# Pacing of the indirect-DMA scatter of token rows into the routed-expert slots (Pool queue, `experts`)

A Trainium2 kernel in raw Bass, reviewed for correctness before it was run.

## The reference

~~~python
import numpy as np
import jax
import jax.numpy as jnp
def _softmax(x, axis=-1):
    return jax.nn.softmax(x, axis=axis)
def _gelu(x):
    return jax.nn.gelu(x, approximate=True)
def _silu(x):
    return jax.nn.silu(x)
def _sigmoid(x):
    return jax.nn.sigmoid(x)
def _layernorm(x, axis=-1, eps=1e-05):
    m = jnp.mean(x, axis=axis, keepdims=True)
    v = jnp.var(x, axis=axis, keepdims=True)
    return (x - m) / jnp.sqrt(v + eps)
def _scatter_add(tgt, idx, src, axis=0):
    return tgt.at[idx].add(src)
def _segment_sum(src, seg, n):
    return jax.ops.segment_sum(src, seg, n)
kernel_name = 'mk_recurrent_d1_jaxref_r8_866521'
def setup_inputs(seed: int=0):
    np.random.seed(seed)
    _w = jnp.asarray
    def _L0_attn_setup():
        import jax, jax.numpy as jnp
        import numpy as np
        B, N, C = (32, 64, 128)
        H = 16
        D = C // H
        MAX_SEQ = 64
        BASE = 10000.0
        def _rope_tables(n, d):
            position = jnp.arange(n, dtype=jnp.float32)[:, None]
            div_term = jnp.exp(jnp.arange(0, d, 2, dtype=jnp.float32) * (-np.log(BASE) / d))
            ang = position * div_term
            return (jnp.sin(ang), jnp.cos(ang))
        def _apply_rope(x, sin, cos):
            x1 = x[..., ::2]
            x2 = x[..., 1::2]
            out = jnp.stack([x1 * cos - x2 * sin, x1 * sin + x2 * cos], axis=-1)
            return out.reshape(*x.shape[:-1], -1)
        key = jax.random.key(seed)
        k1, k2, k3, k4, k5 = jax.random.split(key, 5)
        s = 0.02
        return {'x': jax.random.normal(k1, (B, N, C), dtype=jnp.float32), 'w_qkv': jax.random.normal(k2, (3 * C, C), dtype=jnp.float32) * s, 'b_qkv': jax.random.normal(k3, (3 * C,), dtype=jnp.float32) * s, 'w_lepe': jax.random.normal(k4, (C, 1, 3), dtype=jnp.float32) * s, 'b_lepe': jax.random.normal(k5, (C,), dtype=jnp.float32) * s}
    _L0_attn_in = _L0_attn_setup()
    def _L0_ffn_setup():
        import jax, jax.numpy as jnp
        import numpy as np
        B, T, C = (2, 128, 128)
        H = 512
        E_R, E_S, K = (8, 2, 2)
        def _rmsnorm(x, g):
            eps = jnp.finfo(x.dtype).eps
            return x * jax.lax.rsqrt(jnp.mean(x * x, axis=-1, keepdims=True) + eps) * g
        def _experts_mlp(x, g, W1, b1, W2, b2):
            xn = _rmsnorm(x, g)
            h = jnp.einsum('btc,ech->bteh', xn, W1) + b1
            h = jax.nn.gelu(h, approximate=False)
            return jnp.einsum('bteh,ehc->btec', h, W2) + b2
        key = jax.random.key(seed)
        ks = jax.random.split(key, 12)
        s = 0.02
        return {'u': jax.random.normal(ks[0], (B, T, C), dtype=jnp.float32), 'g_shared': jnp.ones((C,), jnp.float32), 'W1_s': jax.random.normal(ks[1], (E_S, C, H), jnp.float32) * s, 'b1_s': jax.random.normal(ks[2], (E_S, H), jnp.float32) * s, 'W2_s': jax.random.normal(ks[3], (E_S, H, C), jnp.float32) * s, 'b2_s': jax.random.normal(ks[4], (E_S, C), jnp.float32) * s, 'g_routed': jnp.ones((C,), jnp.float32), 'W1_r': jax.random.normal(ks[5], (E_R, C, H), jnp.float32) * s, 'b1_r': jax.random.normal(ks[6], (E_R, H), jnp.float32) * s, 'W2_r': jax.random.normal(ks[7], (E_R, H, C), jnp.float32) * s, 'b2_r': jax.random.normal(ks[8], (E_R, C), jnp.float32) * s, 'centroids': jax.random.normal(ks[9], (C, E_R), jnp.float32) * s}
    _L0_ffn_in = _L0_ffn_setup()
    _d = {'L0_attn_x': _L0_attn_in['x'], 'L0_attn_w_qkv': _L0_attn_in['w_qkv'], 'L0_attn_b_qkv': _L0_attn_in['b_qkv'], 'L0_attn_w_lepe': _L0_attn_in['w_lepe'], 'L0_attn_b_lepe': _L0_attn_in['b_lepe'], 'L0_ffn_g_shared': _L0_ffn_in['g_shared'], 'L0_ffn_W1_s': _L0_ffn_in['W1_s'], 'L0_ffn_b1_s': _L0_ffn_in['b1_s'], 'L0_ffn_W2_s': _L0_ffn_in['W2_s'], 'L0_ffn_b2_s': _L0_ffn_in['b2_s'], 'L0_ffn_g_routed': _L0_ffn_in['g_routed'], 'L0_ffn_W1_r': _L0_ffn_in['W1_r'], 'L0_ffn_b1_r': _L0_ffn_in['b1_r'], 'L0_ffn_W2_r': _L0_ffn_in['W2_r'], 'L0_ffn_b2_r': _L0_ffn_in['b2_r'], 'L0_ffn_centroids': _L0_ffn_in['centroids']}
    _x0 = _d['L0_attn_x']
    _d['L0_attn_x'] = jax.random.normal(jax.random.fold_in(jax.random.key(seed), 1), (4, 1024, 128), dtype=_x0.dtype)
    del _x0
    return _d
def reference(L0_attn_x, L0_attn_w_qkv, L0_attn_b_qkv, L0_attn_w_lepe, L0_attn_b_lepe, L0_ffn_g_shared, L0_ffn_W1_s, L0_ffn_b1_s, L0_ffn_W2_s, L0_ffn_b2_s, L0_ffn_g_routed, L0_ffn_W1_r, L0_ffn_b1_r, L0_ffn_W2_r, L0_ffn_b2_r, L0_ffn_centroids):
    def _L0_attn_ref(x, w_qkv, b_qkv, w_lepe, b_lepe):
        import jax, jax.numpy as jnp
        import numpy as np
        B, N, C = (32, 64, 128)
        H = 16
        D = C // H
        MAX_SEQ = 64
        BASE = 10000.0
        def _rope_tables(n, d):
            position = jnp.arange(n, dtype=jnp.float32)[:, None]
            div_term = jnp.exp(jnp.arange(0, d, 2, dtype=jnp.float32) * (-np.log(BASE) / d))
            ang = position * div_term
            return (jnp.sin(ang), jnp.cos(ang))
        def _apply_rope(x, sin, cos):
            x1 = x[..., ::2]
            x2 = x[..., 1::2]
            out = jnp.stack([x1 * cos - x2 * sin, x1 * sin + x2 * cos], axis=-1)
            return out.reshape(*x.shape[:-1], -1)
        b, n, c = x.shape
        scale = 1.0 / np.sqrt(D)
        sin, cos = _rope_tables(n, D)
        qkv = (x @ w_qkv.T + b_qkv).reshape(b, n, 3, H, D).transpose(2, 0, 3, 1, 4)
        q, k, v = (qkv[0], qkv[1], qkv[2])
        q = jax.nn.elu(q) + 1.0
        k = jax.nn.elu(k) + 1.0
        q = _apply_rope(q, sin, cos)
        k = _apply_rope(k, sin, cos)
        attn = jnp.einsum('bhnd,bhmd->bhnm', q, k) * scale
        attn = jax.nn.softmax(attn, axis=-1)
        attn_out = jnp.einsum('bhnm,bhmd->bhnd', attn, v)
        attn_out = attn_out.transpose(0, 2, 1, 3).reshape(b, n, c)
        v_conv = v.transpose(0, 2, 1, 3).reshape(b, n, c).transpose(0, 2, 1)
        lepe = jax.lax.conv_general_dilated(v_conv, w_lepe, window_strides=(1,), padding=((1, 1),), dimension_numbers=('NCH', 'OIH', 'NCH'), feature_group_count=c) + b_lepe[None, :, None]
        lepe = lepe.transpose(0, 2, 1)
        return attn_out + lepe
    def _L0_ffn_ref(u, g_shared, W1_s, b1_s, W2_s, b2_s, g_routed, W1_r, b1_r, W2_r, b2_r, centroids):
        import jax, jax.numpy as jnp
        import numpy as np
        B, T, C = (2, 128, 128)
        H = 512
        E_R, E_S, K = (8, 2, 2)
        def _rmsnorm(x, g):
            eps = jnp.finfo(x.dtype).eps
            return x * jax.lax.rsqrt(jnp.mean(x * x, axis=-1, keepdims=True) + eps) * g
        def _experts_mlp(x, g, W1, b1, W2, b2):
            xn = _rmsnorm(x, g)
            h = jnp.einsum('btc,ech->bteh', xn, W1) + b1
            h = jax.nn.gelu(h, approximate=False)
            return jnp.einsum('bteh,ehc->btec', h, W2) + b2
        h_s = _experts_mlp(u, g_shared, W1_s, b1_s, W2_s, b2_s).sum(axis=-2)
        scores = jax.nn.sigmoid(u @ centroids)
        gpk, i_topk = jax.lax.top_k(scores, K)
        gk = gpk / scores.sum(axis=-1, keepdims=True)
        routed_all = _experts_mlp(u, g_routed, W1_r, b1_r, W2_r, b2_r)
        routed_topk = jnp.take_along_axis(routed_all, i_topk[..., None], axis=2)
        h_r = (gk[..., None] * routed_topk).sum(axis=-2)
        return u + h_s + h_r
    x = L0_attn_x
    xn = _layernorm(x, axis=-1)
    s = _L0_attn_ref(xn, L0_attn_w_qkv, L0_attn_b_qkv, L0_attn_w_lepe, L0_attn_b_lepe)
    g = _silu(_L0_ffn_ref(xn, L0_ffn_g_shared, L0_ffn_W1_s, L0_ffn_b1_s, L0_ffn_W2_s, L0_ffn_b2_s, L0_ffn_g_routed, L0_ffn_W1_r, L0_ffn_b1_r, L0_ffn_W2_r, L0_ffn_b2_r, L0_ffn_centroids))
    x = x + s * g
    return x
_drawn_inputs = setup_inputs
def setup_inputs(seed=0):
    import zlib
    import numpy as np
    out = dict(_drawn_inputs(seed))
    spreads = {'L0_ffn_g_shared': (1.0, 0.6), 'L0_ffn_g_routed': (1.0, 0.6)}
    factors = {'L0_attn_w_qkv': 7.412,
     'L0_attn_b_qkv': 4.515,
     'L0_attn_w_lepe': 8.0,
     'L0_attn_b_lepe': 4.616,
     'L0_ffn_W1_s': 8.0,
     'L0_ffn_b1_s': 8.0,
     'L0_ffn_W2_s': 8.0,
     'L0_ffn_b2_s': 21.422,
     'L0_ffn_W1_r': 8.0,
     'L0_ffn_b1_r': 35.344,
     'L0_ffn_W2_r': 8.0,
     'L0_ffn_b2_r': 64.0,
     'L0_ffn_centroids': 8.0}
    for name, (base, spread) in spreads.items():
        noise = np.random.default_rng([zlib.crc32(name.encode()), seed]).standard_normal(out[name].shape)
        drawn = base * np.exp(spread * noise) if base else spread * noise
        out[name] = jnp.asarray(drawn.astype(out[name].dtype))
    for name, factor in factors.items():
        out[name] = (out[name] * factor).astype(out[name].dtype)
    return out
~~~

## The kernel before

This version passed the check below.

Parts that the change does not touch are left out, as marked.

~~~python
import concourse.bass as bass
from concourse import mybir
from contextlib import ExitStack
P = 128
C = 128
B, T = 4, 1024
NTOK = B * T
TILES = NTOK // P
BT = T // P
H, D = 16, 8
HG, J = 4, 4
GF = J * D
HID = 512
HT = HID // P
ES, ER = 2, 8
E = ES + ER
TOPK = 2
ROUTED = TOPK * NTOK // 512 + ER - 1
CH = 512
NCH = NTOK // CH
CT = CH // P
B1_AT, B2_AT = HID, HID + HT
W2_ROW = HID + HT + C
SCALE = float(D) ** -0.5
LN_EPS = 1e-5
RMS_EPS = 1.1920929e-07
F32 = mybir.dt.float32
F32R = mybir.dt.float32r
ALU = mybir.AluOpType
ACT = mybir.ActivationFunctionType
AX = mybir.AxisListType
# ... lines 32 to 52 left out
def prologue(nc, keep, ffn, io, psum, ahead):
    QT = BT
    STEPS = 6
    ZERO = ROUTED * C
    with ExitStack() as ctx:
        def sb(name, shape, dt=F32):
            return ctx.enter_context(nc.sbuf_tensor(name, shape, dt))
        def sem(name):
            return ctx.enter_context(nc.semaphore(name))
# ... lines 62 to 134 left out
        @block.gpsimd
        def _(pool):
            nc.gpsimd.memset(zero[:, :], 0.0).then_inc(zero_ok, 1)
        @block.vector
# ... lines 139 to 187 left out
        def _(act):
            act.wait_ge(const_in, 16 * 4)
            for b in range(B):
# ... lines 191 to 199 left out
                for h in range(2):
                    act.wait_ge(xnT_full, 2 * b + h + 1)
                    nc.scalar.activation(xnT[:, b * T + h * CH:b * T + (h + 1) * CH], tr_n[h][:, :],
                                         ACT.Copy).then_inc(xnT_out, 1)
                for h in range(2 if b < B - 1 else 0):
                    act.wait_ge(xrT_full, 2 * b + h + 1)
                    nc.scalar.activation(ffn["xrh"][:, b * T + h * CH:b * T + (h + 1) * CH], tr_r[h][:, :],
                                         ACT.Copy, scale=gains[:, 0:1]).then_inc(xr_hi, 1)
                if b == 1:
                    act.wait_ge(w1_ld, 16)
                    for e in range(ES):
                        nc.scalar.activation(ffn["w1h"][:, e, :], w1_in[:, e, :], ACT.Copy).then_inc(w1_hi, 1)
            act.wait_ge(xr_ok, TILES)
            act.wait_ge(logit_ok, 1)
            nc.scalar.activation(ffn["th"][:, :, :], logit[:, 0:TILES * ER].rearrange("p (t e) -> p t e", e=ER),
                                 ACT.Tanh, scale=0.5).then_inc(th_ok, 1)
            act.wait_ge(th_ok, 1)
        @block.tensor
        def _(pe):
            pe.wait_ge(const_in, 16 * 4)
            for b in range(B):
                for h in range(2):
                    pe.wait_ge(xn_ok, QT * b + 4 * (h + 1))
                    if b > 0:
                        pe.wait_ge(xnT_out, 2 * (b - 1) + h + 1)
                    for k in range(4):
                        last = nc.tensor.transpose(tr_n[h][:, k * P:(k + 1) * P], acc[:, b * QT + 4 * h + k, :],
                                                   ident[:, :])
                    last.then_inc(xnT_full, 1)
                for h in range(2 if b < B - 1 else 0):
                    pe.wait_ge(xr_ok, QT * b + 4 * (h + 1))
                    if b > 0:
                        pe.wait_ge(xrT_out, 2 * (b - 1) + h + 1)
                    for k in range(4):
                        last = nc.tensor.transpose(tr_r[h][:, k * P:(k + 1) * P], xr_all[:, b * QT + 4 * h + k, :],
                                                   ident[:, :])
                    last.then_inc(xrT_full, 1)
                for t in range(b * BT, (b + 1) * BT):
                    if t % BT % CT == 0:
                        pe.wait_ge(xnT_out, 2 * b + t % BT // CT + 1)
                    last = nc.tensor.matmul(logit[:, t * ER:(t + 1) * ER], xnT[:, t * P:(t + 1) * P], cent[:, :],
                                            start=True, stop=True)
            last.then_inc(logit_ok, 1)
def experts(nc, keep, ffn, io, psum, ahead):
    SHARED = NCH
    UNITS = SHARED + ROUTED
    LAG = 2
    HB = 3
    COUNT_AT, CONV_AT, TURN_AT, REST_AT = 3, 0, 5, 6
    CONV_IN = {3: 0, 4: 1, 5: 2, 7: 3}
    SPARE, DEEP = 2, 3
    with ExitStack() as ctx:
        def sb(name, shape, dt=F32):
            return ctx.enter_context(nc.sbuf_tensor(name, shape, dt))
        def sem(name):
            return ctx.enter_context(nc.semaphore(name))
        hidden = [sb(f"hidden{i}", [P, CH]) for i in range(HB)]
        w_raw = [sb(f"w_raw{i}", [P, HID]) for i in range(DEEP)]
        w_hi = [sb(f"w_hi{i}", [P, HID], F32R) for i in range(SPARE)]
        w_lo = [sb(f"w_lo{i}", [P, HID], F32R) for i in range(SPARE)]
        w_2 = [sb(f"w_2{i}", [P, W2_ROW]) for i in range(DEEP)]
        x_tok = [sb(f"x_tok{i}", [P, CT, C]) for i in range(DEEP)]
        x_hi = [sb(f"x_hi{i}", [P, CH], F32R) for i in range(SPARE)]
        x_lo = [sb(f"x_lo{i}", [P, CH], F32R) for i in range(SPARE)]
        y_tok = ffn["y_tok"]
        b2_sum = sb("b2_sum", [P, C])
        warm = sb("warm", [P, 1])
        lying = y_tok[0][:, :, :].rearrange("p t c -> p (t c)")
        v_rows, lepe = ffn["v_rows"], ffn["lepe"]
        score = ffn["spare"][0].rearrange("p (t e) -> p t e", e=ER)
        left = ffn["spare"][1].rearrange("p (t e) -> p t e", e=ER)
        hit = ffn["spare"][2].rearrange("p (t e) -> p t e", e=ER)
        pick = [ffn["spare"][4 + i].rearrange("p (t e) -> p t e", e=ER) for i in range(TOPK)]
        both = sb("both", [P, TILES, ER])
        part = ffn["spare"][3].rearrange("p (t e) -> p t e", e=ER)
        best = sb("best", [P, TILES])
        total = sb("total", [P, TILES])
        rtotal = sb("rtotal", [P, TILES])
        of_tile = ffn["spare"][7].rearrange("p (e t) -> p e t", t=TILES)
        running = ffn["spare"][8].rearrange("p (e t) -> p e t", t=TILES)
        upto = sb("upto", [P, ER])
        count = sb("count", [P, ER])
        over = sb("over", [P, ER, BT])
        blocks = sb("blocks", [P, ER])
        blocks_upto = sb("blocks_upto", [P, ER])
        moved = sb("moved", [P, ER])
        past = sb("past", [P, ROUTED, ER])
        which = sb("which", [P, ROUTED])
        slot = ffn["spare"][6].rearrange("p (t e) -> p t e", e=ER)
        slot_f = [sb(f"slot_f{i}", [P, TILES]) for i in range(TOPK)]
        nil = sb("nil", [P, TILES * ER])
        hid_ps = psum[0:HB]
        y_ps = psum[HB:HB + 2]
        aux = [psum[5], psum[6]]
        passed = sem("f_passed")
        route = sem("f_route")
        both_ok = sem("f_both_ok")
        rank_full = sem("f_rank_full")
        listed = sem("f_listed")
        placed = sem("f_placed")
        ready = sem("f_ready")
        moved_in = [sem(f"f_moved_in{i}") for i in range(TOPK)]
        x_in = [sem(f"f_x_in{i}") for i in range(DEEP)]
        w1_in = [sem(f"f_w1_in{i}") for i in range(DEEP)]
        w2_in = [sem(f"f_w2_in{i}") for i in range(DEEP)]
        aux_full = sem("f_aux_full")
        x_hi_ok = sem("f_x_hi_ok")
        x_lo_ok = sem("f_x_lo_ok")
        w_hi_ok = sem("f_w_hi_ok")
        w_lo_ok = sem("f_w_lo_ok")
        hid_full = sem("f_hid_full")
        gelu_ok = sem("f_gelu_ok")
        down_ok = sem("f_down_ok")
        y_out = sem("f_y_out")
        y_st = ffn["y_st"]
        v_full = sem("f_v_full")
        warm_ok = sem("f_warm_ok")
        rest_full = sem("f_rest_full")
        rest_hi = sem("f_rest_hi")
        rest_ok = sem("f_rest_ok")
        lying_ok = sem("f_lying_ok")
        stood_full = sem("f_stood_full")
        v_ok = sem("f_v_ok")
        conv_own = sem("f_conv_own")
        conv_ok = sem("f_conv_ok")
        turn_full = sem("f_turn_full")
        turn_ok = sem("f_turn_ok")
        ident, xnT, acc, lep = keep["ident"], keep["xnT"], keep["acc"], keep["lep"]
        wv, cols = ffn["wv"], ffn["cols"]
        block = ctx.enter_context(nc.Block())
        def of(u):
            return ES * HT if u < SHARED else HT
        def hids_before(u):
            return ES * HT * min(u, SHARED) + HT * max(0, u - SHARED)
        def steps():
            return [(u, q) for u in range(UNITS) for q in range(of(u))]
        def rest_of(h):
            return slice(NTOK - T + h * CH, NTOK - T + (h + 1) * CH)
        def next_at(u, q):
            return SHARED - 1 <= u < UNITS - 1 and q == (of(u) - 1 if u < SHARED else of(u) - 3)
        def batch_at(u, q, at):
            return CONV_IN.get(u) if q == at else None
        @block.sync
        def _(sp):
            x_v = io["slots"].rearrange("(k t p) c -> k p t c", p=P, t=CT)
            y_v = io["answers"].rearrange("(k t p) c -> k p t c", p=P, t=CT)
            e_now = [None] * DEEP
            def load_first(k):
                i = k % DEEP
                e_now[i] = sp.value_load(keep["expert"][0:1, k:k + 1], min_val=0, max_val=ER - 1)
                if k >= DEEP:
                    sp.wait_ge(x_lo_ok, k - DEEP + 1)
                    sp.wait_ge(w_lo_ok, k - DEEP + 1)
                sp.dma_start(w_raw[i][:, :], io["w1"][:, bass.ds(e_now[i] + ES, 1), :].rearrange("p a n -> p (a n)"))\
                  .then_inc(w1_in[i], 16)
                if k == 0:
                    for j in range(TOPK):
                        sp.wait_ge(moved_in[j], 16 * TILES)
                sp.dma_start(x_tok[i][:, :, :], x_v[k, :, :, :]).then_inc(x_in[i], 16)
            def load_second(k):
                i = k % DEEP
                if k >= DEEP:
                    sp.wait_ge(down_ok, hids_before(SHARED + k - DEEP + 1))
                    sp.wait_ge(y_out, SHARED + k - DEEP + 1)
                sp.dma_start(w_2[i][:, :], io["w2"][:, bass.ds(e_now[i] + ES, 1), :].rearrange("p a n -> p (a n)"))\
                  .then_inc(w2_in[i], 16)
            def store(k):
                sp.wait_ge(y_out, SHARED + k + 1)
                sp.dma_start(y_v[k, :, :, :], y_tok[k % SPARE][:, :, :]).then_inc(y_st[k % SPARE], 16)
            sp.wait_ge(listed, 1)
            for k in range(ROUTED + DEEP):
                if k < ROUTED:
                    load_first(k)
                if 1 <= k <= ROUTED:
                    load_second(k - 1)
                if k >= DEEP:
                    store(k - DEEP)
                ahead.sync(sp, k)
        @block.gpsimd
        def _(pool):
            for k in range(TOPK):
                pool.wait_ge(placed, k + 1)
                for t in range(TILES):
                    nc.gpsimd.indirect_dma_start(out=io["slots"], out_offset=bass.IndirectOffsetOnAxis(
                        ap=keep["slot"][:, k, t:t + 1], axis=0), in_=ffn["xr_all"][:, t, :], in_offset=None)\
                      .then_inc(moved_in[k], 16)
                    if t % 8 == 7:
                        pool.wait_ge(moved_in[k], 16 * (t + 1))
            pool.wait_ge(hid_full, hids_before(SHARED))
            pool.wait_ge(turn_full, 2 * B)
            ahead.gpsimd(pool)
        @block.tensor
        def _(pe):
            pe.sem_inc(passed, 1)
            def prepare(k):
                pe.wait_ge(x_in[k % DEEP], 16 * (k // DEEP + 1))
                if k == 0:
                    pe.wait_ge(turn_ok, 2 * B)
                else:
                    pe.wait_ge(x_lo_ok, k)
                for t in range(CT):
                    last = nc.tensor.transpose(aux[0][:, t * P:(t + 1) * P], x_tok[k % DEEP][:, t, :],
                                               ident[:, :])
                last.then_inc(aux_full, 1)
            def up(u, q):
                n = hids_before(u) + q
                bank = hid_ps[n % HB]
                if n >= HB:
                    pe.wait_ge(gelu_ok, n - HB + 1)
                if u < SHARED:
                    e, m = q // HT, slice(q % HT * P, (q % HT + 1) * P)
                    toks = slice(u * CH, (u + 1) * CH)
                    wh, wl, xh, xl = (ffn["w1h"][:, e, m], ffn["w1l"][:, e, m],
                                      ffn["xrh"][:, toks], ffn["xrl"][:, toks])
                else:
                    k = u - SHARED
                    i, m = k % SPARE, slice(q * P, (q + 1) * P)
                    if q == 0:
                        pe.wait_ge(x_hi_ok, k + 1)
                        pe.wait_ge(x_lo_ok, k + 1)
                        pe.wait_ge(w_hi_ok, k + 1)
                        pe.wait_ge(w_lo_ok, k + 1)
                    wh, wl, xh, xl = w_hi[i][:, m], w_lo[i][:, m], x_hi[i][:, :], x_lo[i][:, :]
                nc.tensor.matmul(bank[:, :], wh, xh, start=True, stop=False)
                nc.tensor.matmul(bank[:, :], wh, xl, start=False, stop=False)
                nc.tensor.matmul(bank[:, :], wl, xh, start=False, stop=True).then_inc(hid_full, 1)
            def down(u, q):
                n = hids_before(u) + q
                bank = y_ps[u % 2]
                if q == 0:
                    if u >= 2:
                        pe.wait_ge(y_out, u - 1)
                    if u >= SHARED:
                        k = u - SHARED
                        pe.wait_ge(w2_in[k % DEEP], 16 * (k // DEEP + 1))
                if u < SHARED:
                    w2 = ffn["w2s"][:, q // HT, q % HT * P:(q % HT + 1) * P]
                else:
                    w2 = w_2[(u - SHARED) % DEEP][:, q * P:(q + 1) * P]
                pe.wait_ge(gelu_ok, n + 1)
                if u < SHARED:
                    nc.tensor.matmul(bank[:, :], w2, hidden[n % HB][:, :], start=q == 0, stop=q == of(u) - 1)\
                      .then_inc(down_ok, 1)
                    return
                for t in range(CT):
                    last = nc.tensor.matmul(bank[:, t * P:(t + 1) * P], hidden[n % HB][:, t * P:(t + 1) * P], w2,
                                            start=q == 0 and t == 0, stop=q == of(u) - 1, skip_group_check=True)
                last.then_inc(down_ok, 1)
            def stand(u):
                pe.wait_ge(lying_ok, u + 1)
                for t in range(CT):
                    last = nc.tensor.transpose(y_ps[u % 2][:, t * P:(t + 1) * P], lying[:, t * P:(t + 1) * P],
                                               ident[:, :])
                last.then_inc(stood_full, 1)
            def count():
                pe.wait_ge(both_ok, 1)
                flat = both[:, :, :].rearrange("p t e -> p (t e)")
                for i, lhs in enumerate(("before", "ones")):
                    nc.tensor.matmul(aux[i][:, 0:TILES * ER], ffn[lhs][:, :], flat, start=True, stop=True)\
                      .then_inc(rank_full, 1)
            def rest():
                pe.wait_ge(placed, 1)
                for h in range(2):
                    for t in range(CT):
                        last = nc.tensor.transpose(aux[h][:, t * P:(t + 1) * P],
                                                   ffn["xr_all"][:, TILES - BT + h * CT + t, :], ident[:, :])
                    last.then_inc(rest_full, 1)
            def v_product(b):
                if b == 0:
                    pe.wait_ge(rest_ok, 2)
                if b > 0:
                    pe.wait_ge(turn_ok, 2 * b)
                for h in range(2):
                    nc.tensor.matmul(aux[h][:, :], wv[:, :], xnT[:, b * T + h * CH:b * T + (h + 1) * CH],
                                     start=True, stop=True).then_inc(v_full, 1)
            def turn(b):
                pe.wait_ge(conv_ok, b + 1)
                pe.wait_ge(v_ok, 2 * b + 2)
                for h in range(2):
                    for t in range(CT):
                        last = nc.tensor.transpose(aux[h][:, t * P:(t + 1) * P],
                                                   lepe[:, (h * CT + t) * P:(h * CT + t + 1) * P], ident[:, :])
                    last.then_inc(turn_full, 1)
            order = steps()
            for i in range(len(order) + LAG):
                if i < len(order):
                    u, q = order[i]
                    up(u, q)
                    if u == 0 and q == COUNT_AT:
                        count()
                    if u == 1 and q == REST_AT:
                        rest()
                    if 1 <= u <= SHARED and q == LAG + 1:
                        stand(u - 1)
                    if batch_at(u, q, CONV_AT) is not None:
                        v_product(CONV_IN[u])
                    if batch_at(u, q, TURN_AT) is not None:
                        turn(CONV_IN[u])
                    if next_at(u, q):
                        prepare(u + 1 - SHARED)
                if i >= LAG:
                    down(*order[i - LAG])
                if i < len(order) and u >= SHARED:
                    ahead.tensor(pe, u - SHARED, q)
        @block.scalar
        def _(act):
            order = steps()
            def split(k):
                i = k % SPARE
                act.wait_ge(w1_in[k % DEEP], 16 * (k // DEEP + 1))
                if k >= SPARE:
                    act.wait_ge(hid_full, hids_before(SHARED + k - SPARE + 1))
                nc.scalar.activation(w_hi[i][:, :], w_raw[k % DEEP][:, :], ACT.Copy).then_inc(w_hi_ok, 1)
                act.wait_ge(aux_full, k + 1)
                nc.scalar.activation(x_hi[i][:, :], aux[0][:, :], ACT.Copy,
                                     scale=ffn["gain_r"][:, 0:1]).then_inc(x_hi_ok, 1)
            for n, (u, q) in enumerate(order):
                if u < SHARED:
                    bias = ffn["w2s"][:, q // HT, B1_AT + q % HT:B1_AT + q % HT + 1]
                else:
                    k = u - SHARED
                    bias = w_2[k % DEEP][:, B1_AT + q:B1_AT + q + 1]
                    if q == 0:
                        act.wait_ge(w2_in[k % DEEP], 16 * (k // DEEP + 1))
                act.wait_ge(hid_full, n + 1)
                if n >= HB:
                    act.wait_ge(down_ok, n - HB + 1)
                nc.scalar.activation(hidden[n % HB][:, :], hid_ps[n % HB][:, :], ACT.Gelu, bias=bias)\
                  .then_inc(gelu_ok, 1)
                if u == 1 and q == REST_AT + 1:
                    for h in range(2):
                        act.wait_ge(rest_full, h + 1)
                        nc.scalar.activation(ffn["xrh"][:, rest_of(h)], aux[h][:, :], ACT.Copy,
                                             scale=ffn["gains"][:, 0:1]).then_inc(rest_hi, 1)
                if 1 <= u <= SHARED and q == LAG:
                    act.wait_ge(down_ok, hids_before(u))
                    if u > 1:
                        act.wait_ge(stood_full, u - 1)
                    nc.scalar.activation(lying[:, :], y_ps[(u - 1) % 2][:, :], ACT.Copy).then_inc(lying_ok, 1)
                if batch_at(u, q, CONV_AT + 1) is not None:
                    b = CONV_IN[u]
                    for h in range(2):
                        act.wait_ge(v_full, 2 * b + h + 1)
                        if b > 0:
                            act.wait_ge(conv_ok, b)
                        nc.scalar.activation(v_rows[:, h * CH:(h + 1) * CH], aux[h][:, :],
                                             ACT.Identity, bias=cols[:, 4:5]).then_inc(v_ok, 1)
                if u >= SHARED:
                    ahead.scalar(act, u - SHARED, q)
                if next_at(u, q):
                    split(u + 1 - SHARED)
            nc.scalar.activation(warm[:, :], ffn["gain_r"][:, :], ACT.Exp).then_inc(warm_ok, 1)
            act.wait_ge(warm_ok, 1)
        @block.vector
        def _(dve):
            nc.vector.memset(nil[:, :], 0.0).then_inc(ready, 1)
            dve.wait_ge(ready, 1)
            def over_experts(m):
                return m.rearrange("p (t a) -> p t a", a=1).broadcast_to([P, TILES, ER])
            r = Chain(dve, route)
            def step(ins):
# ... lines 561 to 564 left out
            for k in range(TOPK):
                src = score if k == 0 else left
                step(nc.vector.reduce_max(best[:, :], src[:, :, :], axis=AX.X))
                step(nc.vector.tensor_tensor(hit[:, :, :], src[:, :, :], over_experts(best[:, :]), ALU.is_ge))
# ... lines 569 to 576 left out
            by_expert = "p (t e) -> p e t"
            step(nc.vector.tensor_copy(of_tile[:, :, :], aux[1][:, 0:TILES * ER].rearrange(by_expert, e=ER)))
            step(nc.vector.tensor_tensor_scan(running[:, :, :].rearrange("p e t -> p (e t)"),
                                              of_tile[:, :, :].rearrange("p e t -> p (e t)"),
                                              nil[:, :], 0.0, ALU.add, ALU.add))
            step(nc.vector.tensor_copy(upto[:, :], running[:, :, TILES - 1]))
            r.did(nc.vector.tensor_copy(count[:, 0:1], upto[:, 0:1]))
            step(nc.vector.tensor_tensor(count[:, 1:ER], upto[:, 1:ER], upto[:, 0:ER - 1], ALU.subtract))
# ... lines 585 to 595 left out
            step(nc.vector.tensor_tensor(running[:, :, :], running[:, :, :],
                                         moved[:, :].rearrange("p (e a) -> p e a", a=1)
                                         .broadcast_to([P, ER, TILES]), ALU.add))
            step(nc.vector.tensor_tensor(slot[:, :, :],
                                         aux[0][:, 0:TILES * ER].rearrange("p (t e) -> p t e", e=ER),
                                         running[:, :, :].rearrange("p e t -> p t e"), ALU.add))
            for k in range(TOPK):
# ... lines 603 to 625 left out
            def output(u):
                if u < SHARED:
                    dve.wait_ge(stood_full, u + 1)
                else:
                    dve.wait_ge(down_ok, hids_before(u + 1))
                y = y_ps[u % 2][:, :].rearrange("p (t c) -> p t c", c=C)
                if u < SHARED:
# ... lines 633 to 635 left out
                    nc.vector.tensor_tensor(rows, rows, over_tiles(b2_sum[:, :]), ALU.add).then_inc(ready, 1)
                else:
                    k = u - SHARED
                    if k >= SPARE:
# ... lines 640 to 670 left out
            for u, q in steps():
# ... lines 672 to 679 left out
                if batch_at(u, q, TURN_AT) is not None:
                    take_turned(CONV_IN[u])
                if q == (LAG if u > SHARED else LAG + 1) and u > 0:
                    output(u - 1)
                if u >= SHARED:
# ... lines 685 to 692 left out
def attention(nc, keep, io, psum, first_stages):
    N = B * HG
    KT = T // P
    QH = T // CH
    SLOTS = QH * KT * J
    GROUPS = QH * KT
    HALVES = 2 * KT * J
    SB, MB = 3, 3
    W = 3 * GF
    ROWS = 32
    QROWS, SHIFT = D * J, 3 * D * J
    V_AT, V_ROW = 2 * D, 6 * D
    ROUNDS = 7
    LEAD = 45
    FRONT_STEPS, POOL_OUT = 11, 1
    AT_SHIFT1, AT_QKV, AT_RAW, AT_SHIFT0, AT_OUT = 23, (13, 17), (58, 61), 54, 7
    MAX_MOVES, SCORE_MOVES = 2 + 2 * J, 2 + J
    ADD_AT, TANH_AT = 2, 20
    with ExitStack() as ctx:
        def sb(name, shape, dt=F32):
            return ctx.enter_context(nc.sbuf_tensor(name, shape, dt))
        def sem(name):
            return ctx.enter_context(nc.semaphore(name))
# ... lines 716 to 788 left out
        def batch_of(n):
            return n // HG if 0 <= n < N and n % HG == 0 else None
        def gated_in(n):
            return n // HG if 0 <= n < N and n % HG == 1 else None
        def has(n):
            if type(n) is not int:
# ... lines 795 to 835 left out
        def lone(n, s):
            return s - (SLOTS - LEAD) if type(n) is int and n == N - 1 and s >= SLOTS - LEAD else None
        def score_bank(n, par, s):
            if lone(n, s) is not None and lone(n, s) % (SB + MB) < MB:
                return m_ps[lone(n, s) % (SB + MB)]
            return s_ps[(s + par) % SB]
        def ahead(n, par, s):
            a, m, f = has(n)
            if s < SLOTS - LEAD:
                return (n, par, s + LEAD) if a else None
            return (n + 1, 1 - par, s + LEAD - SLOTS) if m else None
        def rounds_before(n):
            if type(n) is int and n < 1:
# ... lines 849 to 852 left out
        def round_bank(n, r):
            return first_round_ps if n < 0 else shared_ps
        def max_bank(par, k, lone_bank):
            return first_max_ps if lone_bank else m_ps[(k + par) % MB]
        def schedule(n):
            a, m, f = has(n)
# ... lines 859 to 869 left out
        def at(n, slot):
            return [(kind, part, rounds_before(n) + i) for s, kind, part, i in schedule(n) if s == slot]
        def values(pool, m, par):
            if not (type(m) is int and m < 2):
                pool.wait_ge(pv_ok, GROUPS * (m - 1) + 2)
            wait_apart(pool, front_ok, 3 * m + 1, passed)
            nc.gpsimd.tensor_copy(v_st[par][:, :, :, V_AT:V_AT + D].rearrange("p t j d -> p (t j) d"),
                                  v_raw[par][:, :, :, :].rearrange("p t j d -> p (t j) d")).then_inc(v_st_ok, 1)
# ... lines 878 to 899 left out
        def place_ones(sp, par):
            sp.wait_ge(unit_ok, 1)
            sp.wait_ge(mask_ok, 4 * (par + 1))
            ones = raw[0:2, :] if par == 0 else k_mask[0][SHIFT:SHIFT + 2 * J:J, 0, :]
            for j in range(J):
                sp.dma_start(k_mask[par][SHIFT + j:SHIFT + 2 * J:J, j, :].bitcast(F32),
# ... lines 906 to 910 left out
        def pe_maxima(pe, m, par, k, lone_bank=False):
            qt, j, kh = k // 2 // J, k // 2 % J, k % 2
            if k == 0:
                pe.wait_ge(max_rows_in[par], 16 * MAX_MOVES * (m // 2 + 1))
            pe.wait_ge(max_ok, HALVES * (m + 2) + (MB + k if lone_bank else turn(par, k)))
            nc.tensor.matmul(max_bank(par, k, lone_bank)[:, :], q_mask[par][:, j, qt * P:(qt + 1) * P],
                             k_raw[par][:, kh * CH:(kh + 1) * CH], start=True, stop=True).then_inc(max_full, 1)
# ... lines 918 to 1021 left out
        def clear(par):
            for mask, rows in ((q_mask, k_raw), (k_mask, q_raw)):
                nc.gpsimd.memset(rows[par][:, :].bitcast(F32), 0.0).then_inc(mask_ok, 1)
                nc.gpsimd.memset(mask[par][:, :, :].bitcast(F32), 0.0).then_inc(mask_ok, 1)
        def begin_pool(pool):
            for i in range(2):
                nc.gpsimd.memset(v_st[i][:, :, :, 0:V_AT], 0.0).then_inc(v_pad_ok, 1)
# ... lines 1029 to 1032 left out
            for f in range(2):
                front(pool, nc.gpsimd, f, f, Chain(pool, pool_own, f * FRONT_STEPS, passed))
                if f == 0:
                    values(pool, 0, 0)
        def begin_sp(sp):
            for dst, src in ((w_all, "wqkv"), (bias, "bqkv"), (cosine, "cosine"), (sine, "sine")):
                sp.dma_start(dst[:, :, :], io[src]).then_inc(w_in if dst is w_all else const_in, 16)
        BEFORE = {(1, 0): (-2, AT_QKV[0]), (1, 2): (-2, AT_QKV[1]),
                  (6, 0): (-2, AT_RAW[0]), (6, 2): (-2, AT_RAW[1]),
                  (7, 1): (-1, AT_QKV[0]), (7, 3): (-1, AT_QKV[1])}
        FIRST_MAX = 10
        for i in range(LEAD):
            BEFORE[FIRST_MAX + i // 4, i % 4] = (-1, SLOTS - LEAD + i)
        class Ahead:
# ... lines 1047 to 1072 left out
            @staticmethod
            def gpsimd(pool):
                pool.wait_ge(const_in, 48)
                begin_pool(pool)
            @staticmethod
            def sync(sp, step):
# ... lines 1079 to 1143 left out
        @block.gpsimd
        def _(pool):
            def gather(b, first, last):
                if b > 0:
                    pool.wait_ge(added, KT * TOPK * b)
                for i in range(first, last):
                    k, t = i // KT, i % KT
# ... lines 1151 to 1154 left out
                    if i % 2 == 1:
                        pool.wait_ge(picked_in, 16 * (KT * TOPK * b + i + 1))
            def gathers(n):
                b = (n + 2) // HG
# ... lines 1159 to 1161 left out
            def silu(b):
                ts = slice(b * KT, (b + 1) * KT)
                own = Chain(pool, silu_own, 3 * b)
                pool.wait_ge(tanh_ok, b + 1)
                own.did(nc.gpsimd.tensor_scalar(tanh_b[:, :, :], tanh_b[:, :, :], 0.5, 0.5, ALU.mult, ALU.add))
                own.settle()
# ... lines 1168 to 1170 left out
                own.settle()
                pool.wait_ge(x_b_in, 16 * (b + 1))
                nc.gpsimd.tensor_tensor(lep[:, ts, :], lep[:, ts, :], x_b[:, :, :], ALU.add).then_inc(silu_ok, 1)
                pool.wait_ge(silu_ok, b + 1)
            def combine(n, base):
                own = Chain(pool, pool_own, base, passed)
                pool.wait_ge(attn_ok, QH * (n + 1))
                if n > 0:
                    pool.wait_ge(res_st, 16 * n)
                ts = slice((n // HG) * KT, (n // HG + 1) * KT)
                fs = slice((n % HG) * GF, (n % HG + 1) * GF)
# ... lines 1182 to 1187 left out
            def body(n, par):
# ... lines 1189 to 1195 left out
                if own_front(n):
                    front(pool, nc.gpsimd, n + 2, par, Chain(pool, pool_own, own.take(FRONT_STEPS), passed))
                if m:
                    values(pool, n + 1, 1 - par)
                if n == 0:
                    answers_stored(pool)
                    gather(0, 0, KT * TOPK)
                gathers(n)
            items(pool, body)
        @block.tensor
        def _(pe):
            pe.wait_ge(v_pad_ok, 6)
            pe.sem_inc(pv_ok, 2)
            def score(n, par, s):
# ... lines 1210 to 1217 left out
                elif lone(n, s) < MB:
                    pe.wait_ge(max_ok, HALVES * (n + 3) + MB)
                else:
                    pe.wait_ge(exp_ok, SLOTS * n + s + 1 - MB)
                nc.tensor.matmul(score_bank(n, par, s)[:, :], k_mask[par][:, j, kt * P:(kt + 1) * P],
# ... lines 1223 to 1296 left out
def build(nc, io):
    with ExitStack() as ctx:
        keep = {
            "ident": ctx.enter_context(nc.sbuf_tensor("ident", [P, P], F32)),
            "xnT": ctx.enter_context(nc.sbuf_tensor("xnT", [P, NTOK], F32)),
            "acc": ctx.enter_context(nc.sbuf_tensor("acc", [P, TILES, C], F32)),
            "lep": ctx.enter_context(nc.sbuf_tensor("lep", [P, TILES, C], F32)),
            "gate": ctx.enter_context(nc.sbuf_tensor("gate", [P, TOPK, TILES], F32)),
            "slot": ctx.enter_context(nc.sbuf_tensor("slot_i", [P, TOPK, TILES], mybir.dt.uint32)),
            "expert": ctx.enter_context(nc.sbuf_tensor("expert", [P, ROUTED], mybir.dt.int32)),
        }
        io["slots"] = nc.dram_tensor("slots", [ROUTED * CH, C], F32).ap()
        io["answers"] = nc.dram_tensor("answers", [ROUTED * CH, C], F32).ap()
        psum = [ctx.enter_context(nc.psum_tensor(f"ps{i}", [P, 512], F32)) for i in range(8)]
# ... lines 1311 to 1313 left out
        def run(c2, ahead, tiles):
# ... lines 1315 to 1327 left out
            ffn["spare"] = spare
            small = {"rank": [TILES, ER], "before": [P], "ones": [P], "steps": [BT], "places": [ROUTED],
                     "th": [TILES, ER], "w2s": [ES, W2_ROW], "wv": [C], "cols": [5], "gain_r": [1], "gains": [2],
                     "xr_all": [TILES, C]}
            ffn |= {k: c2.enter_context(nc.sbuf_tensor(k, [P, *n], F32)) for k, n in small.items()}
            prologue(nc, keep, ffn, io, psum, ahead)
            experts(nc, keep, ffn, io, psum, ahead)
        attention(nc, keep, io, psum, first_stages)
def kernel(**inputs):
# ... lines 1337 to 1353 left out
    arrays = {
        "x": lay(a["attn_x"]),
        "ident": np.eye(P, dtype=np.float32),
        "rank": lay(np.broadcast_to(np.arange(ER, 0, -1, dtype=np.float32), (P, TILES, ER))),
        "cosine": table(np.cos),
        "sine": table(np.sin),
# ... lines 1360 to 1377 left out
    io = {k: nc.dram_tensor(f"in_{k}", v.shape, mybir.dt.from_np(v.dtype), kind="ExternalInput").ap()
          for k, v in arrays.items()}
    io["out"] = nc.dram_tensor("out", (B, T, C), F32, kind="ExternalOutput").ap()
# ... lines 1381 to 1384 left out
~~~

## The change

The Pool engine scatters 32 tiles of token rows per top-k choice into `io["slots"]` and pauses after every eighth DMA to bound the number outstanding. The change lets the queue run on across those pauses. At tiles 7, 15 and 23 it asks only that all but the last two transfers be complete, so descriptor generation for the next group overlaps the tail of the previous one. At the last tile of each choice it still waits for every transfer.

~~~diff
--- before.py
+++ after.py
@@ -383,9 +383,9 @@
                     nc.gpsimd.indirect_dma_start(out=io["slots"], out_offset=bass.IndirectOffsetOnAxis(
                         ap=keep["slot"][:, k, t:t + 1], axis=0), in_=ffn["xr_all"][:, t, :], in_offset=None)\
                       .then_inc(moved_in[k], 16)
                     if t % 8 == 7:
-                        pool.wait_ge(moved_in[k], 16 * (t + 1))
+                        pool.wait_ge(moved_in[k], 16 * (t + 1 if t == TILES - 1 else t - 1))
             pool.wait_ge(hid_full, hids_before(SHARED))
             pool.wait_ge(turn_full, 2 * B)
             ahead.gpsimd(pool)
         @block.tensor
~~~

## The check

The check is the build for the chip, then a run in the instruction-level simulator with its race detector on. The run must end, and the outputs must be finite and agree with the reference within bounds. The ways it can end:

A. it passes
B. a data race: two accesses to the same memory (SBUF, PSUM or DRAM) that nothing orders, a PSUM bank conflict among them
C. a semaphore race: a wait that different increments can meet, or an increment or clear that is not ordered with a wait and can change what the wait sees
D. deadlock or hang: instructions wait on each other for ever, whether the build finds the cycle, the simulator stops, or the run times out
E. NaN or inf turns up in an output or on the way
F. wrong values: finite, but they differ from the reference by more than the check allows
G. a read of memory that was never written or still holds another tile's data, or an access out of bounds
H. the build refuses the kernel: no space, an operand or instruction that the hardware rules do not allow, or a check of the builder such as low-precision accumulation
I. the chip stops the program with an error

## The review, before the run

**What changed.** Only the threshold of the pacing wait on `moved_in[k]` changes. `TILES = 4*1024/128 = 32` and `TOPK = 2`. Each DMA does `.then_inc(moved_in[k], 16)`.

| t | issued | highest possible count | wait before | wait after |
|---|---|---|---|---|
| 7 | 8 | 128 | 128 | 96 |
| 15 | 16 | 256 | 256 | 224 |
| 23 | 24 | 384 | 384 | 352 |
| 31 | 32 | 512 | 512 | 512 |

**Deadlock.** Every threshold is at or below what has already been issued, so each wait can be met. The total per semaphore is still 512, which SP's `sp.wait_ge(moved_in[j], 16 * TILES)` requires. Safe.

**Data order on `slots`.** SP issues its first `x_tok` load from `slots` only after both semaphores reach 512, which needs every increment. Later loads follow on SP. No reader uses the partial waits.

**Writes against writes.** The old version already had eight scatters into `io["slots"]` in flight with nothing between them, and it passed. The new version can have about ten. Destination rows come from the same `keep["slot"]`, so they are no less distinct than before.

**Sources.** `ffn["xr_all"]` and `keep["slot"]` are only read here. `pool.wait_ge(placed, k + 1)` still precedes each choice. The t = 31 wait drains a choice before Pool moves on to `hid_full`, `turn_full` and `ahead.gpsimd(pool)`, so no source is released under a transfer.

**Between choices.** k = 1 uses its own semaphore, and k = 0 has been drained by then. No carry-over.

**Pool queue depth.** About ten 128-row scatters instead of eight is a small rise in descriptors. Nothing shown puts a limit there.

**Shapes, dtypes, PSUM, numerics.** Untouched.

**The semaphore itself: least trust.** Before the change, every wait on `moved_in[k]` equalled the sum of all increments issued so far. Only one set of increments could meet it: all of them.

At t = 7 the new wait is 96 while eight mutually unordered DMAs can add up to 128. DMAs 0 to 5 can meet it, but so can 2 to 7. So can twelve of sixteen engine completions from each of the eight, with no transfer finished. The intended meaning, "DMAs 0 to 5 are done", is not what 96 says. The same holds at 224 of 256 and at 352 of 384. With two choices that makes six such waits.

Being on one Pool queue does not order the completions. The Trainium skill's DMA page says that an intermediate value does not tell which bytes have landed, that two DMAs in flight on one semaphore can fill each other's count, and that one semaphore per in-flight slot is needed.

The rest of the visible kernel waits for no such intermediate value:
- `x_in`, `w1_in` and `w2_in` have one semaphore per `DEEP` buffer.
- `y_st` has one per `SPARE` buffer.
- `w_in` is kept apart from `const_in`.
- The later gather waits for `16 * (KT * TOPK * b + i + 1)`, everything issued so far.

No visible DMA wait elsewhere asks for less than everything outstanding on its semaphore.

**Would it matter?** The values would very likely be right, since the full waits guard every consumer. A run without the detector would probably agree with the reference. The race detector judges the wait itself, however, and a wait that different increments can meet is a semaphore race whether or not data hangs on it. The way to pass is that the detector treats one Pool queue's completions as ordered, or ignores a wait that no access depends on.

Chances: A 24%, B 2%, C 69%, D 1%, E 0.5%, F 1%, G 0.5%, H 1%, I 1%.

Forecast: C

## The result

The version failed with a semaphore race.

~~~text
SemaphoreRace: Pool (I-1226) waits for semaphore $181 f_moved_in0 >= 96, which can be met by Pool (I-1202) (incremented it to 16), Pool (I-1205) (incremented it to 32), Pool (I-1208) (incremented it to 48), Pool (I-1211) (incremented it to 64), Pool (I-1214) (incremented it to 80), Pool (I-1217) (incremented it to 96) and also by Pool (I-1208) (incremented it to 48), Pool (I-1211) (incremented it to 64), Pool (I-1214) (incremented it to 80), Pool (I-1217) (incremented it to 96), Pool (I-1220) (incremented it to 112), Pool (I-1223) (incremented it to 128): on hardware the wait may pass after either.
~~~

## Why

The fault is the one changed line:

`pool.wait_ge(moved_in[k], 16 * (t + 1 if t == TILES - 1 else t - 1))`

The message can be counted out. It names `f_moved_in0`, which is `moved_in[0]`, so k = 0. The threshold 96 equals `16 * (t - 1)` only at t = 7, so I-1226 is the first pacing wait of the first choice.

By then the loop has issued eight scatters, t = 0 to 7, each with `.then_inc(moved_in[k], 16)`. These are the eight instructions I-1202 to I-1223 in the message, with running totals 16 to 128. The semaphore can therefore reach 128, and the wait asks for 96, which any six of the eight can supply.

The tool prints two such sets:
- I-1202 to I-1217, the first six, which match the reading "all but the last two".
- I-1208 to I-1223, the last six, in which the two oldest scatters need not have finished.

The "incremented it to" figures are totals in program order. Nothing orders the completions of the eight scatters among themselves, although one loop on Pool issues them. A bare count cannot say which of them are done, so the wait has no single meaning.

Before the change the threshold was `16 * (t + 1)`. At t = 7, 15, 23 and 31 that gave 128, 256, 384 and 512, the full sum issued on that semaphore. Only the complete set can meet such a wait, and that version passed. The two versions differ in this line alone, so the pair of runs isolates it.

By the same arithmetic the waits for 224 of 256 and 352 of 384 are open to several sets, and so are all three for k = 1. The message names only the first. The last wait of each choice, 512 of 512, is still exact.

No repair is shown. The smallest one is to put back `16 * (t + 1)`, which is the earlier version that passed. It cures the ambiguity and gives up the overlap.

To keep both an overlap and the pacing waits at t = 7, 15 and 23 here, the scatters that may stay in flight need a semaphore of their own, and every pacing wait of Pool must ask for all that Pool has issued on its semaphore so far. For example, tiles with t % 8 of 6 or 7 could count on a second semaphore, one for each choice. At t = 7, 15 and 23 Pool would wait for all of the first (96, 192, 288). Before each new pair it would wait for all of the second. At t = 31 it would wait for both. SP's `sp.wait_ge(moved_in[j], 16 * TILES)` could then not be met, since the first semaphore ends at 384. It would have to become a wait for 384 on the first and one for 128 on the second. Not run.

The rest of the routing code has nothing to do with the failure. SP's wait for 512 is met only by all 32 scatters of a choice, and `placed` still guards the sources.

The evidence does not settle whether the later waits would be reported as well, whether the changed version gives right values, whether it would have been faster, or why the original set its bound at eight scatters.

## On a chip

By the visible code no wrong data should follow on a chip, since SP reads `slots` only after both semaphores reach 512, which needs every scatter. The early waits would not limit the transfers in flight as written, because the Trainium skill's DMA page says an intermediate count does not show which bytes have landed. The Trainium skill's page on debugging hangs lists too many descriptors for the Pool queue's SBUF carveout as a cause of hangs. Whether the extra outstanding scatters come near that limit is settled by nothing shown.

## The review in hindsight

The review was right. What decided it was setting each threshold beside the largest count possible at that point, 96 against 128, and asking which increments could make up 96. It named "DMAs 0 to 5" and "2 to 7", the two sets the tool printed. It also kept apart whether values would suffer and whether the wait is well defined, so the full wait at t = 31 did not talk it out of the fault.

There is one real flaw. "The new version can have about ten" transfers in flight takes the new wait at its intended meaning, which the same review later refutes with "twelve of sixteen engine completions from each of the eight, with no transfer finished". If all eight may be unfinished when the wait passes, eight more are issued before the next one, so sixteen can be in flight at t = 15. The "Pool queue depth" line rests on the same low figure and passes over the descriptor carveout named above. Neither touches the forecast.

## What to carry to other kernels

When a change lowers a wait's threshold to let some DMAs stay in flight, compare it with everything that can have been issued on that semaphore before the wait passes. If several unordered DMAs share the semaphore and the threshold is below their sum, different subsets may be able to meet it, and the race detector rejected such a wait here although a later full wait guards the data. Issue from one queue does not order completions. To wait for some transfers and not others, give them separate semaphores and wait for the full count on each.
